# A change to a kernel

A Trainium2 kernel in raw Bass. Each change is traced through the code before it is run; then its result is given, and at the end why.

## The inputs

The reference program's inputs, by name, type and shape:

~~~text
x: float32 [3125, 64]
src: int32 [100000]
dst: int32 [100000]
edge_attr_32: float32 [100000, 32]
L0_gnn_u: float32 [64, 32]
L0_gnn_W1: float32 [160, 32]
L0_gnn_b1: float32 [32]
L0_gnn_W2: float32 [32, 32]
L0_gnn_b2: float32 [32]
L0_gnn_W3: float32 [32, 32]
L0_gnn_b3: float32 [32]
L0_gnn_W4: float32 [160, 32]
L0_gnn_b4: float32 [32]
L0_gnn_W5: float32 [32, 32]
L0_gnn_b5: float32 [32]
L0_gnn_W6: float32 [32, 64]
L0_gnn_b6: float32 [64]
L1_gnn_Wq0: float32 [64, 64]
L1_gnn_bq0: float32 [64]
L1_gnn_Wk0: float32 [64, 64]
L1_gnn_bk0: float32 [64]
L1_gnn_Wv0: float32 [64, 64]
L1_gnn_bv0: float32 [64]
L1_gnn_Ws0: float32 [64, 64]
L1_gnn_bs0: float32 [64]
L1_gnn_ln0_g: float32 [64]
L1_gnn_ln0_b: float32 [64]
L1_gnn_Wq: float32 [3, 64, 64]
L1_gnn_bq: float32 [3, 64]
L1_gnn_Wk: float32 [3, 64, 64]
L1_gnn_bk: float32 [3, 64]
L1_gnn_Wv: float32 [3, 64, 64]
L1_gnn_bv: float32 [3, 64]
L1_gnn_Ws: float32 [3, 64, 64]
L1_gnn_bs: float32 [3, 64]
L1_gnn_ln_g: float32 [3, 64]
L1_gnn_ln_b: float32 [3, 64]
L2_gnn_W1: float32 [4, 4]
L2_gnn_W2: float32 [16, 16]
L2_gnn_epsilons: float32 [4]
L2_gnn_mlp1_w: float32 [16, 128]
L2_gnn_mlp1_b: float32 [16]
L2_gnn_mlp2_w: float32 [6, 16]
L2_gnn_mlp2_b: float32 [6]
L3_gnn_attn_w: float32 [128, 1]
L3_gnn_lin_w: float32 [64, 128]
L3_gnn_lin_b: float32 [64]
~~~

## The kernel

This version passes the check below. Parts that the changes do not touch are left out, as marked.

~~~python
from contextlib import ExitStack, contextmanager
import numpy as np
import concourse.bass as bass
from concourse import mybir
from concourse.alu_op_type import AluOpType as ALU
F32 = mybir.dt.float32
I32 = mybir.dt.int32
U32 = mybir.dt.uint32
BF16 = mybir.dt.bfloat16
ACT = mybir.ActivationFunctionType
AX = mybir.AxisListType
ds = bass.ds
P = 128
N = 3125
# ... lines 15 to 75 left out
def chunked(dram, lo=0, hi=NP):
    return dram[lo:hi, :].rearrange("(c p) f -> p c f", p=P)
# ... lines 78 to 91 left out
def setup_phase(nc, io, dram, keep):
    with phase(nc, "su") as ph:
# ... lines 94 to 120 left out
        away, has = ph.sb("away", [P, NC]), ph.sb("has", [P, NC])
# ... lines 122 to 171 left out
        def _(pool):
# ... lines 173 to 196 left out
            for n, (lo, hi) in enumerate(COLUMNS):
                pool.wait_ge(idx_ready, n + 1)
                for c in range(lo, hi):
# ... lines 200 to 238 left out
        def _(dve):
# ... lines 240 to 264 left out
            for lo, hi in COLUMNS:
                for c in range(lo, hi):
                    s.do(dve.tensor_scalar(hits[:, :], tile_last[:, :], keep["nid"][:, c:c + 1], None, ALU.is_le, ALU.add,
                                           accum_out=bound_tile[:, c:c + 1]))
                s.do(dve.tensor_scalar(bound_tile[:, lo:hi], bound_tile[:, lo:hi], float(T - 1), None, ALU.min))
                dve.tensor_copy(bound_idx[:, lo:hi], bound_tile[:, lo:hi]).then_inc(idx_ready, 1)
# ... lines 271 to 278 left out
            def window_ends(lo, hi):
                for c in range(lo, hi):
# ... lines 281 to 296 left out
            s.do(dve.tensor_scalar(has[:, :], keep["degree"][:, :], 0.0, None, ALU.is_gt))
            s.do(dve.tensor_tensor(bound_tile[:, :], bound_tile[:, :], has[:, :], ALU.mult))
# ... lines 299 to 314 left out
def message_phase(nc, io, dram, keep):
    with phase(nc, "ms") as ph:
# ... lines 317 to 373 left out
        def _(sp):
# ... lines 375 to 398 left out
            with sp.Fori(0, CB // 2):
                for u in range(2):
# ... lines 401 to 412 left out
                    for lo, hi in ((0, 112), (112, ND5 * HI)):
                        sp.dma_start(prefix[lo:hi, ds(first, 4 * PB), :], sums[u][lo:hi, :, :]).then_inc(sums_st[u], 16)
# ... lines 415 to 536 left out
        def _(pe):
# ... lines 538 to 545 left out
            def counts(b, k):
# ... lines 547 to 558 left out
            def body(it, counting, last):
                for u in range(2):
                    b = it * 2 + u
                    if counting:
                        counts(b, 0)
# ... lines 564 to 568 left out
                    if counting:
                        counts(b, 1)
# ... lines 571 to 575 left out
                    if counting:
                        counts(b, 2)
# ... lines 578 to 580 left out
                    if counting:
                        counts(b, 3)
# ... lines 583 to 647 left out
def node_phase(nc, io, dram, keep):
    with phase(nc, "nd") as ph:
# ... lines 650 to 654 left out
        has, inv = ph.sb("has", [P, NC]), ph.sb("inv", [P, NC])
# ... lines 656 to 691 left out
        def _(dve):
# ... lines 693 to 700 left out
            s.do(dve.tensor_scalar(has[:, :], keep["degree"][:, :], 0.0, None, ALU.is_gt))
            s.do(dve.tensor_tensor(inv[:, :], inv[:, :], has[:, :], ALU.mult))
# ... lines 703 to 713 left out
            dve.tensor_tensor(cat[:, :, F + M:P], runs[:, :, M:2 * M], spread(has[:, :], M), ALU.mult).then_inc(joined, 1)
# ... lines 715 to 753 left out
SW = 512
# ... lines 755 to 759 left out
HALVES = [(0, 3 * SW), (3 * SW, N)]
AUG = F + 1
assert NG == 7 and NS == 4
class Softmax:
    def __init__(self, nc, ph, dram, l, ring, buffers, unroll, ahead, counts=False, by_scalar=(0, 2, 4, 6), by_vector=(1, 3, 5), whole=True):
        self.l, self.ring, self.buffers, self.unroll, self.ahead, self.counts = l, ring, buffers, unroll, ahead, counts
# ... lines 766 to 768 left out
        self.logs_d = dram["logs"].rearrange("(c p) s -> c p s", p=P)
        self.logs = [ph.sb(f"logs{k}", [P, NP]) for k in range(buffers)]
# ... lines 771 to 773 left out
        self.sums = ph.sb("sums", [P, NP if whole else ring * P])
        self.fold = ph.sb("fold", [P, F])
        self.parts = ph.sb("parts", [P, 2 * NC])
        if whole:
            self.den = ph.sb("den_all", [P, NC])
        self.peaks = ph.sb("peaks", [P, NS])
        self.neg = [ph.sb(f"neg{u}", [P, 1]) for u in range(unroll)]
        self.pa = ph.ps("pa", [P, 8, SW])
        self.flat = self.pa[:, :, :].rearrange("p b n -> p (b n)")
        self.logs_in = [ph.sem(f"logs_in{k}") for k in range(buffers)]
        if counts:
            self.tiny = ph.sb("tiny", [P, 1])
            self.before = [ph.sb(f"before{u}", [P, NP]) for u in range(2)]
            self.prefix_d = dram["prefix"]
            self.counted, self.logged, self.evened = (ph.sem(n) for n in ("counted", "logged", "evened"))
            self.upto_in = [ph.sem(f"upto_in{k}") for k in range(buffers)]
            self.before_in = [ph.sem(f"before_in{u}") for u in range(2)]
            self.stored = [ph.sem(f"stored{k}") for k in range(buffers)]
        self.ready, self.peaked, self.negated, self.exped, self.turned_es, self.even, self.odd, self.weighed, self.summed = (
            ph.sem(n) for n in ("ready", "peaked", "negated", "exped", "turned_es", "even", "odd", "weighed", "summed"))
        self.folded = ph.sem("folded")
    def loop(self, eng, body):
        if self.counts:
            for c in range(NC):
                body(c, c)
            return
        turns = (NC - self.ahead) // self.unroll
        with eng.Fori(0, turns) as it:
            for i in range(self.unroll):
                body(it * self.unroll + i, i)
        for c in range(turns * self.unroll, NC):
            body(c, c)
    def has(self, c):
        return type(c) is not int or c < NC
    def load(self, sp, meanwhile=lambda: None):
        n = self.buffers
        if self.counts:
            meanwhile()
            for c in range(NC):
                sp.wait_ge(self.evened, c * 2 + 2)
                sp.dma_start(self.logs_d[c], self.logs[c % n][:, 0:N]).then_inc(self.stored[c % n], 16)
            for k in range(n):
                sp.wait_ge(self.stored[k], 16 * len(range(k, NC, n)))
            return
        for k in range(n):
            sp.dma_start(self.logs[k][:, 0:N], self.logs_d[k]).then_inc(self.logs_in[k], 16)
        meanwhile()
        used, done = (sp.alloc_register(f"{name}{self.l}") for name in ("logs_used", "chunks_done"))
        sp.reg_mov(used, 0)
        sp.reg_mov(done, 0)
        def again(k):
            sp.reg_add(used, used, NS)
            sp.reg_add(done, done, 1)
            n_used, n_done = sp.snap(used), sp.snap(done)
            sp.wait_ge(self.ready, 1)
            sp.wait_ge(self.peaked, n_used)
            sp.dma_start(self.logs[k][:, 0:N], self.logs_d[n_done + (n - 1)]).then_inc(self.logs_in[k], 16)
        with sp.Fori(0, (NC - n) // n):
            for k in range(n):
                again(k)
        for c in range((NC - n) // n * n, NC):
            if c + n < NC:
                again(c % n)
    def pool_counts(self, pool, upto, before, after):
        def gather(c):
            k = c % self.buffers
            if c >= self.buffers:
                pool.wait_ge(self.peaked, (c - self.buffers + 1) * NS)
                pool.wait_ge(self.stored[k], 16 * (c // self.buffers))
            pool.indirect_dma_start(self.logs[k][:, :], None, self.prefix_d,
                                    bass.IndirectOffsetOnAxis(upto[:, c:c + 1].bitcast(U32), 0)).then_inc(self.upto_in[k], 16)
            if c >= 2:
                pool.wait_ge(self.counted, c - 1)
            pool.indirect_dma_start(self.before[c % 2][:, :], None, self.prefix_d,
                                    bass.IndirectOffsetOnAxis(before[:, c:c + 1].bitcast(U32), 0)).then_inc(self.before_in[c % 2], 16)
        for c in range(NC):
            gather(c)
            after(c)
    def vector_counts(self, dve, c):
        dve.wait_ge(self.upto_in[c % self.buffers], 16 * (c // self.buffers + 1))
# ... lines 854 to 862 stand in the diff
        dve.wait_ge(self.logged, c * 2 + h + 1)
        part = self.logs[c % self.buffers][:, HALVES[h][0]:HALVES[h][1]]
        dve.scalar_tensor_tensor(part, part, OFF, part, ALU.mult, ALU.min).then_inc(self.evened, 1)
    def turn(self, pe, ident, c, i, g):
        if g in (0, 3):
            pe.wait_ge(self.exped, c * 2 + (2 if g else 1))
        for j, (k, m) in enumerate(GROUPS[g]):
            ins = pe.transpose(self.pa[0:m, 4 + g % 3, P * j:P * j + P], self.xs[i % self.ring][:, P * k:P * k + m], ident)
        ins.then_inc(self.turned_es, 1)
    def apply(self, pe, c, i, w):
        if w == 0:
            pe.wait_ge(self.summed, c + 1)
        if w == NG - 1:
            pe.reg_add(self.evens, self.evens, len(self.by_scalar))
            n = pe.snap(self.evens)
            pe.wait_ge(self.ready, 1)
            pe.wait_ge(self.even, n)
        elif w in self.by_vector:
            pe.wait_ge(self.odd, c * len(self.by_vector) + self.by_vector.index(w) + 1)
        else:
            pe.wait_ge(self.even, c * len(self.by_scalar) + self.by_scalar.index(w) + 1)
        for k, m in GROUPS[w]:
            lo = F * (k % 2)
            ins = pe.matmul(self.pa[lo:lo + F, 7, 0:P], self.v[0:m, k, :], self.esT[0:m, k, :],
                            start=(k < 2), stop=(k >= NC - 2), tile_position=(0, lo))
        if w == NG - 1:
            ins.then_inc(self.weighed, 1)
    def fold_sums(self, pe, weight):
        for c in range(NC):
            if c == NC - 1:
                pe.wait_ge(self.summed, NC + 1)
            ins = pe.matmul(self.flat[:, F * c:F * c + F], self.sums[:, P * c:P * c + P], weight, start=True, stop=True)
        ins.then_inc(self.folded, 1)
    def group(self, g):
        k, m = GROUPS[g][0]
        n = len(GROUPS[g])
        return self.esT[0:m, k:k + n, :].rearrange("p k n -> p (k n)"), self.pa[0:m, 4 + g % 3, 0:P * n]
    def scalar_even(self, act, c, g):
        act.wait_ge(self.turned_es, c * NG + g + 1)
        to, of = self.group(g)
        act.activation(to, of, ACT.Copy).then_inc(self.even, 1)
    def scalar_exp(self, act, c, i, h):
        if h == 0:
            act.wait_ge(self.negated, c + 1)
        part = self.xs[i % self.ring][:, HALVES[h][0]:HALVES[h][1]]
        act.activation(part, part, ACT.Exp, bias=self.neg[i % self.unroll][:, 0:1],
                       accum_out=self.parts[:, ds(c * 2 + h, 1)]).then_inc(self.exped, 1)
    def vector_counters(self, dve):
        self.loads, self.blocks = dve.alloc_register(f"loads{self.l}"), dve.alloc_register(f"blocks{self.l}")
        dve.reg_mov(self.loads, 0)
        dve.reg_mov(self.blocks, 0)
    def tensor_counter(self, pe):
        self.evens = pe.alloc_register(f"evens{self.l}")
        pe.reg_mov(self.evens, 0)
# ... lines 917 to 927 stand in the diff
                dve.wait_ge(self.ready, 1)
                dve.wait_ge(self.logs_in[i % self.buffers], n_in)
        dve.reg_add(self.blocks, self.blocks, 1)
        n = dve.snap(self.blocks)
        dve.wait_ge(self.ready, 1)
        dve.wait_ge(scored, n)
        dve.tensor_tensor_reduce(xs[:, lo:lo + m], scores(b, lo, m), logs[:, lo:lo + m],
                                 1.0, -3e38, ALU.add, ALU.max, self.peaks[:, b:b + 1]).then_inc(self.peaked, 1)
    def vector_neg(self, dve, c, i):
        neg = self.neg[i % self.unroll]
        dve.wait_ge(self.peaked, (c + 1) * NS)
        dve.tensor_reduce(neg[:, :], self.peaks[:, :], AX.X, ALU.max).then_inc(self.dv, 1)
        dve.wait_ge(self.dv, c + 1)
        dve.tensor_scalar(neg[:, :], neg[:, :], -1e29, -1.0, ALU.max, ALU.mult).then_inc(self.negated, 1)
    def vector_odd(self, dve, c, g):
        dve.wait_ge(self.turned_es, c * NG + g + 1)
        to, of = self.group(g)
        dve.tensor_copy(to, of).then_inc(self.odd, 1)
    def vector_out(self, dve, c, i):
        dve.wait_ge(self.weighed, c + 1)
        dve.tensor_copy(self.sums[:, ds(c * P, P)], self.pa[:, 7, 0:P]).then_inc(self.summed, 1)
    def scalar_out(self, act, c):
        act.wait_ge(self.weighed, c + 1)
        act.activation(self.sums[:, ds(c * P, P)], self.pa[:, 7, 0:P], ACT.Copy).then_inc(self.summed, 1)
    def scalar_sums(self, act, c, i):
        lo = P * (i % self.ring)
        act.wait_ge(self.weighed, c + 1)
        act.activation(self.sums[:, lo:lo + P], self.pa[:, 7, 0:P], ACT.Copy).then_inc(self.summed, 1)
    def vector_fold(self, dve, ident):
        dve.tensor_tensor(self.fold[:, :], ident[:, 0:F], ident[:, F:P], ALU.add)
    def vector_mean(self, dve, s, out):
        dve.wait_ge(self.exped, 2 * NC)
        s.do(dve.tensor_reduce(self.den[:, :], self.parts[:, :].rearrange("p (c h) -> p c h", h=2), AX.X, ALU.add))
        s.do(dve.tensor_scalar(self.den[:, :], self.den[:, :], 1e-30, None, ALU.max))
        s.do(dve.reciprocal(self.den[:, :], self.den[:, :]))
        dve.wait_ge(self.folded, 1)
        s.mark(dve.tensor_tensor(out, self.flat[:, 0:NC * F].rearrange("p (c f) -> p c f", f=F), spread(self.den[:, :]), ALU.mult))
def conv_weights(ctx, nc, k):
    def sb(name, shape):
        return ctx.enter_context(nc.sbuf_tensor(f"conv{k}_{name}", shape, F32))
    return {"q": sb("wq", [AUG, 2 * F]), "k": sb("wk", [AUG, F]), "vs": sb("wvs", [AUG, 2 * F]),
            "gain": sb("gain", [P, F]), "offset": sb("offset", [P, F])}
CONV_LOADS = 12
def load_conv_weights(sp, io, w, l, weighted):
    if l == 0:
        W = {k: io[f"L1_gnn_W{k}0"] for k in "qkvs"}
        B = {k: io[f"L1_gnn_b{k}0"] for k in "qkvs"}
        g_d, b_d = io["L1_gnn_ln0_g"], io["L1_gnn_ln0_b"]
    else:
        W = {k: io[f"L1_gnn_W{k}"][l - 1] for k in "qkvs"}
        B = {k: io[f"L1_gnn_b{k}"][l - 1, :] for k in "qkvs"}
        g_d, b_d = io["L1_gnn_ln_g"][l - 1, :], io["L1_gnn_ln_b"][l - 1, :]
    for to, columns in ((w["k"], "k"), (w["q"], "qq"), (w["vs"], "vs")):
        for n, of in enumerate(columns):
            sp.dma_start(to[0:F, F * n:F * n + F], W[of]).then_inc(weighted, 16)
            sp.dma_start(to[F:AUG, F * n:F * n + F], row(B[of])).then_inc(weighted, 16)
    sp.dma_start(w["gain"][:, :], row(g_d).to_broadcast([P, F])).then_inc(weighted, 16)
    sp.dma_start(w["offset"][:, :], row(b_d).to_broadcast([P, F])).then_inc(weighted, 16)
def conv_phase(nc, io, dram, keep, l):
    with phase(nc, f"c{l}") as ph:
        weights = keep["conv"][l % 2]
        kT, qT = ph.sb("kT", [P, NP]), ph.sb("qT", [P, NP])
        q_st = [ph.sb(f"q_st{u}", [P, P]) for u in range(3)]
        res = ph.sb("res", [P, NC, F])
        sm = Softmax(nc, ph, dram, l, ring=3, buffers=3, unroll=3, ahead=2, counts=(l == 0), whole=False)
        joined, scaled = ph.sb("joined", [P, 3, F]), ph.sb("scaled", [P, F])
        den, stats, moments = ph.sb("den", [P, 1]), ph.sb("stats", [P, 6]), ph.sb("moments", [P, 3, 2])
        variance, last_variance, power = (ph.sb(n, [P, 1]) for n in ("variance", "last_variance", "power"))
        rstd = [ph.sb(f"rstd{u}", [P, 1]) for u in range(3)]
        last_stats, last_moments, last_rstd = ph.sb("last_stats", [P, 6]), ph.sb("last_moments", [P, 2]), ph.sb("last_rstd", [P, 1])
        sm.dv = ph.sem("peak_steps")
        v, pa, flat = sm.v, sm.pa, sm.flat
        hT = sm.esT[:, :, :].rearrange("p k n -> p (k n)")
        (blank, weighted, turned, flipped_even, flipped_odd, q_made, k_made, vs_made, q_out, k_even, k_odd, vs_out, staged, scored,
         dv, spread_known, guarded, rooted, halved, read_back, last_known, last_rooted, finished) = (ph.sem(n) for n in (
             "blank", "weighted", "turned", "flipped_even", "flipped_odd", "q_made", "k_made", "vs_made", "q_out", "k_even", "k_odd",
             "vs_out", "staged", "scored", "dv", "spread_known", "guarded", "rooted", "halved", "read_back", "last_known",
             "last_rooted", "finished"))
        block = ph.block()
        h = keep["x"] if l == 0 else keep["h"]
# ... lines 1008 to 1065 left out
        def _(pe):
# ... lines 1067 to 1145 left out
                if type(c) is int and c + 3 >= NC:
                    pe.wait_ge(sm.peaked, NC * NS)
                pe.matmul(pa[:, 3, 0:F], sm.sums[:, P * (i % 3):P * (i % 3) + P], sm.fold[:, :], start=True, stop=True).then_inc(sm.folded, 1)
            def body(c, i, earlier):
                def look(b):
                    if sm.has(c + 2):
                        scores(c + 2, i + 2, b)
                def turn(g):
                    sm.turn(pe, keep["ident"][:, :], c, i, g)
                def apply(g):
                    sm.apply(pe, c, i, g)
                turn(0)
                turn(1)
                turn(2)
                look(0)
                if i:
                    pe.wait_ge(read_back, c)
                look(1)
                apply(0)
                apply(1)
                turn(3)
                turn(4)
                apply(2)
                turn(5)
                apply(3)
                turn(6)
                look(2)
                look(3)
                if i:
                    fold(earlier(1), i - 1)
                apply(4)
                apply(5)
                apply(6)
            loop(pe, body)
            pe.wait_ge(sm.summed, NC + 1)
            fold(NC - 1, NC - 1)
        @block.vector
        def _(dve):
            if l == 0:
                dve.memset(sm.tiny[:, :], 1e-18)
            sm.vector_fold(dve, keep["ident"])
            dve.sem_inc(sm.ready, 1)
            for g in (1, 3, 5):
                lo, m = BANKS[g]
                dve.wait_ge(turned, g + 1)
                dve.tensor_copy(hT[0:F, lo:lo + m], pa[0:F, g, 0:m]).then_inc(flipped_odd, 1)
            for g in (1, 3, 5):
                lo, m = BANKS[g]
                dve.wait_ge(k_made, g + 1)
                dve.tensor_copy(kT[F:P, lo:lo + m], pa[F:P, g, 0:m]).then_inc(k_odd, 1)
            sm.vector_counters(dve)
            if l == 0:
                for c in range(3):
                    sm.vector_counts(dve, c)
                for c in range(2):
                    for hf in range(2):
                        sm.vector_logs(dve, c, hf)
            def of_pair(b, lo, m):
                return flat[:, 2 * SW * (b % 2):2 * SW * (b % 2) + m]
            def values(g):
                k, n = GROUPS[g][0][0], len(GROUPS[g])
                vs = pa[:, VS_BANK[g], 0:P * n].rearrange("p (c f) -> p c f", f=P)
                dve.wait_ge(vs_made, g + 1)
                dve.tensor_copy(v[:, k:k + n, :], vs[:, :, 0:F])
                if l:
                    dve.tensor_tensor(res[:, k:k + n, :], vs[:, :, F:P], h[:, k:k + n, :], ALU.add).then_inc(vs_out, 1)
                else:
                    dve.tensor_copy(res[:, k:k + n, :], vs[:, :, F:P]).then_inc(vs_out, 1)
            for b in range(NS):
                sm.vector_peak(dve, 0, 0, b, of_pair, scored)
            sm.vector_neg(dve, 0, 0)
            sm.vector_peak(dve, 1, 1, 0, of_pair, scored)
            sm.vector_peak(dve, 1, 1, 1, of_pair, scored)
            values(0)
            values(1)
            sm.vector_peak(dve, 1, 1, 2, of_pair, scored)
            values(2)
            values(3)
            sm.vector_peak(dve, 1, 1, 3, of_pair, scored)
            sm.vector_neg(dve, 1, 1)
# ... lines 1226 to 1232 stand in the diff
            PER = JOIN + FINISH + SETTLE
            def stage_steps(c, part):
                if type(c) is int and c < 0:
                    return Steps(dve, dv, 0)
                return Steps(dve, dv, c * PER + (JOIN, JOIN + FINISH, PER + JOIN - SETTLE, JOIN + FINISH)[part])
            def chunk(t, c):
                return t[:, ds(c, 1), :].rearrange("p o f -> p (o f)")
            def join(c, i, s):
                a, m = joined[:, i % 3, :], moments[:, i % 3, :]
                dve.wait_ge(sm.ready, 1)
                dve.wait_ge(sm.exped, c * 2 + 2)
                s.do(dve.tensor_scalar(den[:, :], sm.parts[:, ds(c * 2, 1)], sm.parts[:, ds(c * 2 + 1, 1)], 1e-30, ALU.add, ALU.max))
                s.do(dve.reciprocal(den[:, :], den[:, :]))
                dve.wait_ge(sm.folded, c + 1)
                s.do(dve.scalar_tensor_tensor(a, pa[:, 3, 0:F], den[:, 0:1], chunk(res, c), ALU.mult, ALU.add))
                dve.sem_inc(read_back, 1)
                s.do(dve.bn_stats(stats[:, :], a))
                dve.sem_inc(halved, 1)
                dve.bn_aggr(m, stats[:, :]).then_inc(spread_known, 1)
            def finish(c, i, s):
                a, m = joined[:, i % 3, :], moments[:, i % 3, :]
                dve.wait_ge(spread_known, c + 1)
                s.do(dve.scalar_tensor_tensor(a, a, m[:, 0:1], weights["gain"][:, :], ALU.subtract, ALU.mult))
                dve.wait_ge(rooted, c + 1)
                s.do(dve.scalar_tensor_tensor(a, a, rstd[i % 3][:, 0:1], weights["offset"][:, :], ALU.mult, ALU.add))
                if l < 3:
                    s.mark(dve.tensor_scalar(chunk(keep["h"], c), a, 0.0, None, ALU.max))
                    return
                s.do(dve.scalar_tensor_tensor(scaled[:, :], a, 0.0, chunk(keep["x"], c), ALU.max, ALU.add))
                s.do(dve.bn_stats(last_stats[:, :], scaled[:, :]))
                dve.sem_inc(halved, 1)
                dve.bn_aggr(last_moments[:, :], last_stats[:, :]).then_inc(last_known, 1)
            def settle(c, s):
                dve.wait_ge(last_rooted, c + 1)
                dve.wait_ge(last_known, c + 1)
                s.mark(dve.tensor_scalar(chunk(keep["x"], c), scaled[:, :], last_moments[:, 0:1], last_rstd[:, 0:1], ALU.subtract, ALU.mult))
            def body(c, i, earlier):
                def peak(b):
# ... lines 1271 to 1283 stand in the diff
                peak(2)
# ... lines 1285 to 1297 stand in the diff
            if l == 3:
                settle(NC - 2, stage_steps(NC - 2, 2))
            finish(NC - 1, NC - 1, stage_steps(NC - 1, 0))
            if l == 3:
                settle(NC - 1, stage_steps(NC - 1, 3))
        @block.scalar
        def _(act):
            for g in (0, 2, 4, 6):
                lo, m = BANKS[g]
                act.wait_ge(turned, g + 1)
                act.activation(hT[0:F, lo:lo + m], pa[0:F, g, 0:m], ACT.Copy).then_inc(flipped_even, 1)
            def q_rows(g):
                lo, m = BANKS[g]
                act.wait_ge(q_made, g + 1)
                act.activation(qT[:, lo:lo + m], pa[:, Q_BANK[g], 0:m], ACT.Copy, scale=float(F) ** -0.5).then_inc(q_out, 1)
            def stage(c, i):
                act.activation(q_st[i % 3][:, :], qT[:, ds(c * P, P)], ACT.Copy).then_inc(staged, 1)
            q_rows(0)
            act.wait_ge(q_out, 1)
            stage(0, 0)
            for g in (0, 2, 4, 6):
                lo, m = BANKS[g]
                act.wait_ge(k_made, g + 1)
                act.activation(kT[0:F, lo:lo + m], pa[0:F, g, 0:m], ACT.Copy).then_inc(k_even, 1)
            stage(1, 1)
            stage(2, 2)
            if l == 0:
                for c in range(3):
                    sm.scalar_logs(act, c)
            for g in range(1, NG):
                q_rows(g)
            act.wait_ge(q_out, NG)
            for hf in range(2):
# ... lines 1331 to 1338 stand in the diff
                    stage(c + 3, i + 3)
                if sm.has(c + 1):
                    sm.scalar_exp(act, c + 1, i + 1, 0)
                sm.scalar_even(act, c, 4)
                sm.scalar_even(act, c, 6)
# ... lines 1344 to 1349 stand in the diff
WS = 2 * H16 + F
SB = 8
TB = 4 * SB
HB = QT // SB
SBLK = SB * P
RING = 3
TURN = 2 * RING
assert HB % TURN == 1 and HB > TURN
assert NC <= TB and HB % 2 == 1 and HB * SB == QT and 2 * H16 == M
TAB_LOADS = 10
AHEAD = 2
def table_weights(ctx, nc):
    def sb(name, shape):
        return ctx.enter_context(nc.sbuf_tensor(f"tab_{name}", shape, F32))
    return {"w1": sb("w1", [F, D4]), "w2": sb("w2", [F, H16]), "mix": sb("mix", [F, 2 * H16 + F])}
def load_table_weights(sp, io, w, weighted):
    for d in range(D4):
        lo = H16 * d
        sp.dma_start(w["w1"][lo:lo + H16, :], io["L2_gnn_W1"][:, d:d + 1].rearrange("a b -> b a").to_broadcast([H16, D4]), allow_slow_non_contiguous=True).then_inc(weighted, 16)
        sp.dma_start(w["w2"][lo:lo + H16, :], io["L2_gnn_W2"].rearrange("a b -> b a"), allow_slow_non_contiguous=True).then_inc(weighted, 16)
    sp.dma_start(w["mix"][:, 0:H16], io["mlp1_T"][0:F, :]).then_inc(weighted, 16)
    sp.dma_start(w["mix"][:, H16:2 * H16], io["mlp1_T"][F:2 * F, :]).then_inc(weighted, 16)
class SheafFirst:
    def __init__(self, ph):
        self.got_s = ph.sb("got_s1", [P, TB, WS])
        self.st_src = ph.sb("st_src1", [P, SB, 4], I32)
        self.got, self.staged = ph.sem("got1"), ph.sem("staged1")
    def stage(self, dve, keep):
        dve.tensor_copy(self.st_src[:, :, :].rearrange("p i k -> p k i"),
                        keep["src"][:, :].rearrange("p (k t) -> p k t", k=4)[:, :, 0:SB]).then_inc(self.staged, 1)
    def gather(self, pool, dram, lo, hi):
        pool.wait_ge(self.staged, 1)
        for i in range(lo, hi):
            for k in range(4):
                pool.indirect_dma_start(
                    self.got_s[:, 4 * i + k, :], None, dram["sheaf_src"],
                    bass.IndirectOffsetOnAxis(self.st_src[:, i, k:k + 1].bitcast(U32), 0)).then_inc(self.got, 16)
def sheaf_tables_phase(nc, io, dram, keep):
    with phase(nc, "st") as ph:
        xT = ph.sb("xT", [F, NP])
        same, of_block = ph.sb("same", [F, H16]), ph.sb("of_block", [F, D4])
        w1x, w2x = ph.sb("w1x", [F, D4, H16]), ph.sb("w2x", [F, D4, H16])
        both, full = ph.sb("both", [F, 2 * H16 + F]), ph.sb("full", [F, 2 * H16 + F])
        root = ph.sb("root", [P, NC])
        heads = ph.sb("heads", [P, M])
        pt = ph.ps("pt", [P, 8, SW])
        turned, even, odd, made, halved, tabled, rooted, dv, built, combined, stored, spread_in, heads_in = (ph.sem(n) for n in (
            "turned", "even", "odd", "made", "halved", "tabled", "rooted", "dv", "built", "combined", "stored", "spread", "heads_in"))
        block = ph.block()
        src_tab, dst_tab, first, weights = keep["src_tab"], keep["dst_tab"], keep["first_block"], keep["tab"]
        SPLIT = 4
        WIDE = 2 * H16 + F
        @block.sync
        def _(sp):
            lo = 4 * SPLIT
            sp.wait_ge(tabled, SPLIT)
            sp.dma_start(chunked(dram["table_dst"], 0, P * lo), dst_tab[:, 0:lo, :]).then_inc(stored, 16)
            sp.dma_start(chunked(dram["sheaf_src"], 0, P * lo), src_tab[:, 0:lo, :]).then_inc(stored, 16)
            sp.wait_ge(tabled, NG)
            sp.dma_start(chunked(dram["table_dst"], P * lo), dst_tab[:, lo:NC, :]).then_inc(stored, 16)
            sp.dma_start(chunked(dram["sheaf_src"], P * lo), src_tab[:, lo:NC, :]).then_inc(stored, 16)
            sp.wait_ge(stored, 64)
        @block.gpsimd
        def _(pool):
            def scatter(c):
                pool.indirect_dma_start(dram["spread"], bass.IndirectOffsetOnAxis(keep["first_idx"][:, c:c + 1].bitcast(U32), 0),
                                        dst_tab[:, c, :], None).then_inc(spread_in, 16)
            for g in range(NG):
                if g == NG - 2:
                    pool.wait_ge(stored, 64)
                    pool.indirect_dma_start(heads[:, :], None, dram["table_dst"],
                                            bass.IndirectOffsetOnAxis(keep["head_idx"][:, 0:1].bitcast(U32), 0)).then_inc(heads_in, 16)
                pool.wait_ge(tabled, g + 1)
                for c, _m in GROUPS[g]:
                    scatter(c)
            first.gather(pool, dram, 0, AHEAD)
            pool.wait_ge(spread_in, 16 * NC)
            pool.wait_ge(heads_in, 16)
            pool.dma_start(dram["spread"][0:EP, :].rearrange("(q e) f -> q e f", q=4)[:, 0, :], heads[0:4, :]).then_inc(spread_in, 16)
            first.gather(pool, dram, AHEAD, 2 * AHEAD)
# ... lines 1430 to 1866 left out
def sheaf_node_phase(nc, io, dram, keep):
    with phase(nc, "sn") as ph:
        agg = ph.sb("agg", [P, NC, F])
        edge_rows = ph.sb("edge_rows", [P, 3, F])
        across, has = ph.sb("across", [P, 3, NC]), ph.sb("has", [P, NC])
# ... lines 1872 to 1892 left out
        def _(dve):
# ... lines 1894 to 1897 left out
            s.do(dve.tensor_scalar(has[:, :], keep["degree"][:, :], 0.0, None, ALU.is_gt))
# ... lines 1899 to 1905 left out
            s.do(dve.tensor_tensor(rest[:, :, :], rest[:, :, :], spread(has[:, :]), ALU.mult))
            s.do(dve.tensor_tensor(rest[:, :, :], rest[:, :, :], keep["loops"][:, :, :], ALU.add))
            s.mark(dve.tensor_tensor(rest[:, :, :], rest[:, :, :], spread(keep["dis"][:, :]), ALU.mult))
            s.mark(dve.tensor_tensor(has[:, :], has[:, :], keep["dis"][:, :], ALU.mult))
# ... lines 1910 to 1917 left out
            def gathered(g):
# ... lines 1919 to 1921 left out
                s.do(dve.tensor_tensor(sums, sums, each(has, k, n), ALU.mult))
# ... lines 1923 to 1966 left out
def attention_phase(nc, io, dram, keep, out):
    with phase(nc, "at") as ph:
# ... lines 1969 to 1979 left out
        sm = Softmax(nc, ph, dram, "a", ring=4, buffers=2, unroll=4, ahead=3, by_scalar=tuple(range(NG)), by_vector=())
        sm.dv = ph.sem("peak_steps")
# ... lines 1982 to 2039 left out
        def _(dve):
# ... lines 2041 to 2074 left out
            def body(c, i):
                if not sm.has(c + 2):
# ... lines 2077 to 2094 left out
        def _(act):
# ... lines 2096 to 2114 left out
            def body(c, i):
                for g in (0, 1, 2):
                    sm.scalar_even(act, c, g)
                if sm.has(c + 1):
# ... lines 2119 to 2121 left out
                if sm.has(c + 1):
# ... lines 2123 to 2126 left out
def program(nc, io, out):
    def scratch(name, shape, dt=F32):
        return nc.dram_tensor(name, shape, dt, kind="Internal").ap()
    dram = {
# ... lines 2131 to 2133 left out
        "logs": scratch("logs", (NP, N)),
# ... lines 2135 to 2208 left out
~~~

## The check

Each version is built for the chip and then run in the instruction-level simulator with its race detector on. The run must end, and the outputs must be finite and agree with the reference within bounds. A version can fail by a data race, a semaphore race, a deadlock, NaN or inf, wrong values, a read of memory that it has not written, or a refusal by the build. The simulator fills memory that was never written with NaN and refuses most reads of bytes that still belong to an earlier tile.

## Change 1, to the kernel above

~~~diff
--- before.py
+++ after.py
@@ -854,9 +854,9 @@
         dve.wait_ge(self.before_in[c % 2], 16 * (c // 2 + 1))
         logs = self.logs[c % self.buffers]
         dve.tensor_tensor(logs[:, 0:N], logs[:, 0:N], self.before[c % 2][:, 0:N], ALU.subtract).then_inc(self.counted, 1)
-    def scalar_logs(self, act, c):
+    def scalar_logs(self, act, c, halves=(0, 1)):
         act.wait_ge(self.counted, c + 1)
-        for lo, hi in HALVES:
+        for lo, hi in (HALVES[h] for h in halves):
             part = self.logs[c % self.buffers][:, lo:hi]
             act.activation(part, part, ACT.Ln, bias=self.tiny[:, 0:1], scale=float(np.e)).then_inc(self.logged, 1)
     def vector_logs(self, dve, c, h):
@@ -917,11 +917,11 @@
     def vector_peak(self, dve, c, i, b, scores, scored):
         xs, logs = self.xs[i % self.ring], self.logs[i % self.buffers]
         lo, m = PAIRS[b]
+        if self.counts and b < 2:
+            dve.wait_ge(self.evened, c * 2 + b + 1)
         if b == 0:
             dve.wait_ge(self.ready, 1)
-            if self.counts:
-                dve.wait_ge(self.evened, c * 2 + 2)
-            else:
+            if not self.counts:
                 if i % self.buffers == 0:
                     dve.reg_add(self.loads, self.loads, 16)
                 n_in = dve.snap(self.loads)
@@ -1226,7 +1226,6 @@
             for g in (4, 5, 6):
                 values(g)
             if l == 0:
-                sm.vector_counts(dve, 3)
                 for hf in range(2):
                     sm.vector_logs(dve, 2, hf)
             JOIN, FINISH, SETTLE = 4, 4 if l == 3 else 3, 1 if l == 3 else 0
@@ -1271,13 +1270,16 @@
                     if sm.has(c + 2):
                         sm.vector_peak(dve, c + 2, i + 2, b, of_pair, scored)
                 def logs(hf):
-                    if l == 0 and sm.has(c + 3):
-                        sm.vector_logs(dve, c + 3, hf)
+                    if l == 0 and c > 0 and sm.has(c + 2):
+                        sm.vector_logs(dve, c + 2, hf)
+                logs(0)
                 sm.vector_odd(dve, c, 1)
                 peak(0)
+                logs(1)
                 sm.vector_odd(dve, c, 3)
                 peak(1)
-                logs(0)
+                if l == 0 and sm.has(c + 3):
+                    sm.vector_counts(dve, c + 3)
                 sm.vector_odd(dve, c, 5)
                 if i > 1:
                     finish(earlier(2), i - 2, stage_steps(earlier(2), 0))
@@ -1285,13 +1287,10 @@
                 peak(3)
                 if sm.has(c + 2):
                     sm.vector_neg(dve, c + 2, i + 2)
-                logs(1)
                 if i:
                     join(earlier(1), i - 1, stage_steps(earlier(2), 1))
                 if l == 3 and i > 1:
                     settle(earlier(2), stage_steps(earlier(2), 2))
-                if l == 0 and sm.has(c + 4):
-                    sm.vector_counts(dve, c + 4)
             loop(dve, body)
             finish(NC - 2, NC - 2, stage_steps(NC - 2, 0))
             join(NC - 1, NC - 1, stage_steps(NC - 2, 1))
@@ -1331,8 +1330,8 @@
                 sm.scalar_exp(act, 0, 0, hf)
             def body(c, i, earlier):
                 sm.scalar_even(act, c, 0)
-                if l == 0 and sm.has(c + 3):
-                    sm.scalar_logs(act, c + 3)
+                if l == 0 and c > 0 and sm.has(c + 2):
+                    sm.scalar_logs(act, c + 2, (1,))
                 sm.scalar_even(act, c, 2)
                 if sm.has(c + 3):
                     act.wait_ge(scored, (c + 1) * NS)
@@ -1344,6 +1343,8 @@
                 if sm.has(c + 1):
                     sm.scalar_exp(act, c + 1, i + 1, 1)
                 sm.scalar_sums(act, c, i)
+                if l == 0 and sm.has(c + 3):
+                    sm.scalar_logs(act, c + 3, (0,))
             loop(act, body)
 D4 = 4
 H16 = F // D4
~~~

### Trace

1. The diff, hunk by hunk.
 - `scalar_logs` gains `halves=(0, 1)`. It still waits `counted`, writes `logs[c % 3]` and increments `logged` once per half.
 - `vector_peak`: with `counts`, b = 0 waits `evened` for `c*2+1` and b = 1 for `c*2+2`. The `else` becomes `if not self.counts`.
 - Vector prologue: `vector_counts(dve, 3)` is removed.
 - Vector body: `logs(hf)` handles chunk c+2 for c > 0, with half 0 at the body's start and half 1 after `peak(0)`. `vector_counts(c + 3)` goes after `peak(1)`; the late `logs(1)` and `vector_counts(c + 4)` are removed.
 - Scalar body: half 1 of c+2 follows `scalar_even(act, c, 0)`.
 - Scalar body end: half 0 of c+3 follows `scalar_sums`.

2. Does every chunk get each step once, in counter order? NC is 25 (3125 columns over blocks of 128). Vector counts: 0, 1, 2 in the prologue, then c+3 in bodies 0 to 21, giving 3 to 24. ScalarE logs: 0, 1, 2 whole; body 0's end does chunk 3 half 0 (`logged` = 7), body 1 does chunk 3 half 1 (8), body 1's end does chunk 4 half 0 (9). Body 21's end does chunk 24 half 0 (49), body 22 half 1 (50). Vector logs: 0, 1, 2 before the loop (`evened` = 6), then body 1 does chunk 3 (7, 8), up to body 22 with chunk 24 (49, 50). `wait_ge(self.logged, c * 2 + h + 1)` asks for 7 and 8 at chunk 3, exactly the matching increments. The guard `c > 0` stops body 0 from redoing chunk 2 on both engines. The counts agree.

3. Does a peak read a half not yet evened? `HALVES` is (0, 1536) and (1536, 3125). `of_pair` gives pairs 2*SW = 1024 wide; the `PAIRS` line itself is left out, but NS = 4 over 3125 columns fits starts 0, 1024, 2048, 3072. Pair 0 ends at 1024, inside half 0; its wait for chunk 3 is `evened` >= 7. Pair 1 spans 1024 to 2048, crossing 1536, and waits for 8. Pairs 2 and 3 have no wait of their own, but follow pair 1 on the same queue, past a wait for completion of both halves. These are explicit semaphores, which matters because the Trainium skill's VectorE page says the drain does not make a same-engine read after write safe. In the body `logs(1)` stands before `peak(1)`, so the awaited increment is issued earlier on that queue. No self-wait.

4. ScalarE reads versus VectorE writes on `logs`. The count subtraction does `.then_inc(self.counted, 1)`; both `scalar_logs` calls start with `act.wait_ge(self.counted, c + 1)`. For chunk 3 half 0, body 0's end waits `counted` >= 4, reached by body 0's `vector_counts(3)`. Half 1 waits for the same value again. Vector logs then wait on `logged`. `evened` has a single incrementing engine, as do `logged` and `counted`, so no threshold can be met by a different engine's increment.

5. Buffer reuse: can gather 3 overwrite `logs[0]` too early? Pool waits `peaked` >= 4 and `stored[0]` >= 16. The four peaks of chunk 0 and its `evened` = 2 come in the prologue. A middle trip: gather 12 waits `peaked` >= 40 (chunks 0 to 9) and `stored[0]` >= 64 (chunks 0, 3, 6, 9). Chunk 9's peaks happen in body 7, and the SP store of chunk 9 waits `evened` >= 20, also from body 7. `vector_counts(12)` comes in body 9. The last, gather 24, waits for chunk 21's peaks, in body 19, well before body 21. `before[c % 2]` is refilled only at `counted` >= c-1, after chunk c-2's subtraction; chunk 3 needs 2. Pool's `after(c)` is left out; later vector counts do not feed any earlier gather.

6. Does the new wait at the start of the vector body close a cycle? Body c's `logs(0)` needs the end of ScalarE's body c-1. That end needs `weighed` >= c, from PE's `apply(6)` on chunk c-1. PE's body c-1 needs there: scores of chunk c+1, consumed by the vector peaks in body c-1; `fold(c-2)`, whose sums come from ScalarE's body c-2; odd groups 1, 3, 5 of chunk c-1, copied in vector body c-1; even groups from ScalarE body c-1. None needs vector body c. `join(c-2)` at the end of vector body c-1 needs that fold, issued before `apply(4)`. ScalarE's half 0 needs `counted` >= c+3, made in vector body c-1. So far acyclic.

7. Now `logs(1)` in body c: it needs ScalarE's half 1 after `scalar_even(c, 0)`. That needs PE's `turn(0)` of chunk c, which waits `exped` >= 2c+1. `scalar_exp(c, 0)` sits in ScalarE body c-1 and needs `negated` >= c+1, from vector body c-2. ScalarE's second-half logs need `counted` >= c+3, done in body c-1. PE reaches `look(0)` from staged chunk c+2, done in ScalarE body c-1. So `peak(0)` and `logs(1)` complete.

8. PE's `wait_ge(read_back, c)` before `look(1)` seems to want `join(c-1)`, which comes at the end of vector body c after `peak(1)`. Is that a cycle? `join(c-1)` waits for `folded` >= c, and `fold(c-1)` is later in the same PE body, so the unchanged order closes only if `read_back` has an earlier increment. Lines 1067 to 1145 and the vicinity are left out; `summed` shows the same offset, with `wait_ge(sm.summed, NC + 1)`. The change moves neither the joins across a peak nor that wait, so it adds no edge here.

9. Other dependents. `peak(c+2)` writes `xs[(c+2) % 3]`, last read by PE's turns of chunk c-1. `vector_odd(dve, c, 1)` still precedes `peak(0)` and waits `turned_es` >= 7c+2, past all seven turns of c-1. At the tail, `fold` with c+3 >= NC waits `peaked` >= 100; chunk 24's peaks are in vector body 22, fed by ScalarE bodies 21 and 22, while that PE wait first comes with fold(22) in body 23. No loop there.

10. Layers with l > 0 and attention have `counts` false: the new wait is skipped and the `logs_in` path stays inside `if not self.counts`. Moved neighbours: `join` now follows `vector_neg` directly for l = 0, as it already does for l > 0 where the removed calls are no-ops. `join` uses `den`, `stats`, `joined`, not `neg` or `peaks`. Operands, tiles and shapes are unchanged; no new allocation.

11. Weighing: the riskiest new access is `peak(0)` reading `logs` while half 1 is still being taken by ScalarE; the regions are disjoint at column 1536 and `evened` >= `c*2+1` covers half 0, with b = 1 waiting for both. The new cross-engine wait at the body start points only to earlier bodies. The unseen `after`, `loop` and `scores` leave a small doubt. The forecast is that the version passes.

Verdict before the run: it passes the check (chance of passing: 90 in 100).

### Result

The version passed the check. It also gave the right result on a Trainium2 chip.

## Why change 1 passed

A near version deadlocked:

~~~text
DeadlockException: Deadlock detected!
simulate(): machine quiescent with 54 timeline(s) still parked — deadlock:
  core 0 I-22371: parked on SemWait { wait: SyncWait { sync_type: semaphore, id: 105, ant_name: Some("c0_evened"), wait_mode: sem_ge_imm, wait_value: Some(8), wait_reg: None }, receive_overhead_ns: 11 }
  core 0 I-2752: parked on SemWait { wait: SyncWait { sync_type: semaphore, id: 105, ant_name: Some("c0_evened"), wait_mode: sem_ge_imm, wait_value: Some(8), wait_reg: None }, receive_overhead_ns: 0 }
[cut]
~~~

From that version to this one:

~~~diff
--- before.py
+++ after.py
@@ -918,9 +918,9 @@
         xs, logs = self.xs[i % self.ring], self.logs[i % self.buffers]
         lo, m = PAIRS[b]
+        if self.counts and b < 2:
+            dve.wait_ge(self.evened, c * 2 + b + 1)
         if b == 0:
             dve.wait_ge(self.ready, 1)
-            if self.counts:
-                dve.wait_ge(self.evened, c * 2 + 2)
-            else:
+            if not self.counts:
                 if i % self.buffers == 0:
                     dve.reg_add(self.loads, self.loads, 16)
~~~

The likeliest break is the first peak of a chunk on the vector queue. After the change `logs(0)`, `peak(0)`, `logs(1)`, `peak(1)` stand in that order, so half 1 is evened after `peak(0)` is issued. For chunk 3, in body 1, `evened` is then 7, not 8. The new line `dve.wait_ge(self.evened, c * 2 + b + 1)` asks for 7 at b = 0 and 8 at b = 1. Each value comes from an instruction earlier on the same queue. With `PAIRS` (not printed) 1024 wide, pair 0 ends inside half 0, which ends at column 1536; later pairs stand behind the wait for 8.

The near version differs in that hunk alone: its b = 0 peak waits for `c * 2 + 2` = 8 before `logs(1)`, whose increment makes 8. The vector queue waits on itself. The message shows two waits on `c0_evened` for 8. One is likely that peak, the other likely the store of chunk 3, `sp.wait_ge(self.evened, c * 2 + 2)`; the message names no engine.

The deciding rule is from the code: an in-order queue cannot pass a wait whose increment it issues later. In the kernel before the change both halves of the chunk were evened a body earlier, so the wait for 8 was safe there.

The trace in hindsight. The forecast was right. Step 3 decided it: it sets the wait of 7 for pair 0 and 8 for pair 1 against the order of `logs(1)` and `peak(1)`. Step 7 adds that half 1 from ScalarE needs nothing after `peak(0)`. Recounted, 7, 8, 40, 64, 100 and 7c+2 hold.

Step 8 rested on left-out lines: `fold(c-1)` comes after the `read_back` wait in the same PE body, and no printed line gives the earlier increment. The pass settles that no deadlock arises there. Step 3 inferred the pair starts, since `PAIRS` is not printed; the pass fits that. Step 5 left `after(c)` open, and the pass closes it as to deadlock.

To carry over. When work on half a buffer is moved behind a reader on the same queue, count the semaphore at that reader: its wait must not ask for an increment that the queue issues later, and its columns must lie in the half already done.
